# A change to a kernel

A Trainium2 kernel in raw Bass. Each change is traced through the code before it is run; then its result is given, and at the end why.

## The inputs

From the reference program:

~~~python
kernel_name = 'mk_xattn_ffn_d1_seqx_r8_220e33'
~~~

The reference program's inputs, by name, type and shape:

~~~text
x: float32 [8, 256, 256]
ctx_2048: float32 [8, 64, 256]
L0_xattn_Wq: float32 [256, 256]
L0_xattn_bq: float32 [256]
L0_xattn_Wkv: float32 [256, 512]
L0_xattn_bkv: float32 [512]
L0_xattn_Wp: float32 [256, 256]
L0_xattn_bp: float32 [256]
L0_ffn_router_w: float32 [8, 256]
L0_ffn_wg: float32 [8, 256, 256]
L0_ffn_wu: float32 [8, 256, 256]
L0_ffn_wd: float32 [8, 256, 256]
~~~

## The kernel

This version passes the check below. Parts that the changes do not touch are left out, as marked.

~~~python
import concourse.bass as bass
from concourse import mybir
from contextlib import ExitStack
import math
class Signal:
    def __init__(self, sem, per_tile):
        self.sem, self.per_tile = sem, per_tile
    def value(self, tile, nth):
        register, offset = tile
        fixed = self.per_tile * offset + nth
        return fixed if register is None else register * self.per_tile + fixed
def cross_attention_moe(nc, x, ctx_t, wq, wkv, wp, biases, router, w_experts, out):
    fp32, bf16, fp16 = mybir.dt.float32, mybir.dt.bfloat16, mybir.dt.float16
    u8, i16 = mybir.dt.uint8, mybir.dt.int16
# ... lines 15 to 17 left out
    P = 128
    TOKENS, D = x.shape
    KEYS = ctx_t.shape[1]
    EXPERTS = router.shape[2]
    HEADS = 16
    HD = D // HEADS
    DC = D // P
    KC = KEYS // P
    TILES = TOKENS // P
    PAIRS = HEADS // 2
# ... lines 28 to 31 left out
    RING = 4
# ... lines 33 to 46 left out
    out_v = out.rearrange("(t p) c -> t p c", p=P)
    ctx = ExitStack()
    with ctx:
        def sb(name, shape, dt):
            return ctx.enter_context(nc.sbuf_tensor(name, shape, dt))
        def pb(name, shape, dt):
            return ctx.enter_context(nc.psum_tensor(name, shape, dt))
        def sem(name):
            return ctx.enter_context(nc.semaphore(name))
# ... lines 56 to 72 left out
        dn_w = sb("dn_w", [P, DC, EXPERTS, D], bf16)
# ... lines 74 to 79 left out
        ident = sb("ident", [P, P], fp32)
        ident_b = sb("ident_b", [P, P], bf16)
# ... lines 82 to 125 left out
        probs = sb("probs", [P, RING, 2, KEYS], fp16)
        probsT = sb("probsT", [P, RING, 2 * KC, P], fp16)
# ... lines 128 to 131 left out
        x2 = sb("x2", [P, 4, D], fp32)
# ... lines 133 to 137 left out
        lnT2 = sb("lnT2", [P, DC, P], fp32)
# ... lines 139 to 141 left out
        a_q = sb("a_q", [P, D], i16)
        aT = sb("aT", [P, DC, P], i16)
# ... lines 144 to 153 left out
        am = sb("am", [P, DC, EXPERTS, P], bf16)
# ... lines 155 to 157 left out
        h_max = sb("h_max", [P, 1], fp32)
        h_abs = sb("h_abs", [P, 1], fp32)
        h_inv = sb("h_inv", [P, 1], fp32)
# ... lines 161 to 169 stand in the diff
        heads_out = pb("heads_out", [P, 2 * D], fp32)
        front = pb("front", [P, 2 * D], fp32)
        back = pb("back", [P, 2 * D], fp32)
        ffn = pb("ffn", [P, 2 * D], fp32)
        front_b = front[:, :].bitcast(bf16).rearrange("p (n q) -> p n q", q=P)
        back_b = back[:, :].bitcast(bf16).rearrange("p (n q) -> p n q", q=P)
        k_psum_v = scores[0][:, :, :].rearrange("p a (b n) -> p (a b) n", n=D)
# ... lines 177 to 189 left out
        idents_ready = sem("idents_ready")
# ... lines 191 to 207 left out
        reached = {e: sem(f"reached_{e}") for e in ("sp", "pool", "dve")}
# ... lines 209 to 218 left out
        y_out = [sem(f"y_out{i}") for i in range(2)]
# ... lines 220 to 236 left out
        exp_done = signal("exp_done", HEADS)
        probsT_done = [signal(f"probsT_done{i}", 16 * PAIRS // RING) for i in range(RING)]
# ... lines 239 to 244 left out
        x2_done = signal("x2_done")
# ... lines 246 to 250 left out
        lnT2_psum = signal("lnT2_psum")
        lnT2_done = signal("lnT2_done")
        logits_psum = signal("logits_psum")
        a_chain = signal("a_chain", 3)
        a_q_done = signal("a_q_done")
        l_chain = signal("l_chain", 3)
        mask_done = signal("mask_done")
# ... lines 258 to 261 left out
        aT_done = signal("aT_done", 16)
        maskT_psum = signal("maskT_psum")
        maskT_done = signal("maskT_done")
        am_done = signal("am_done", DC)
        gu_psum = signal("gu_psum")
        relu_done = signal("relu_done")
        square_done = signal("square_done")
# ... lines 269 to 278 stand in the diff
        y_part_done = signal("y_part_done")
        K_HALF, V_HALF, QP = slice(0, D), slice(D, 2 * D), slice(2 * D, 4 * D)
        key_banks = [a[:, :].bitcast(bf16).rearrange("p (n q) -> p n q", q=P) for a in (back, ffn, heads_out, back)]
        def shift(tile, by):
            return tile[0], tile[1] + by
        def number(tile):
            return tile[1] if tile[0] is None else None
        def exists(tile):
            return tile[0] is not None or 0 <= tile[1] < TILES
        def unit(tile, pair):
            return shift(tile, pair // PAIRS), pair % PAIRS
        def after(eng, what, tile, nth=None):
            if not exists(tile):
                return
            eng.wait_ge(what.sem, what.value(tile, what.per_tile if nth is None else nth))
        def tile_slot(tile, slots):
            return tile[1] % slots
        def parity(tile):
            return tile[1] % 2
# ... lines 298 to 309 left out
        FOURTH_LAST, THIRD_LAST, NEXT_LAST, LAST = ((None, TILES - 4), (None, TILES - 3), (None, TILES - 2),
                                                    (None, TILES - 1))
        def gate_bank(t):
# ... lines 313 to 318 stand in the diff
            return tile_slot(t, 4)
        def arrived(eng, sems, t):
            p = parity(t)
            fixed = 8 * (t[1] - p) + 16
            eng.wait_ge(sems[p], fixed if t[0] is None else t[0] * 8 + fixed)
# ... lines 324 to 326 left out
        def _(sp):
            def rows(v, t):
                return v[t[1]] if t[0] is None else v[t[0] + t[1]]
            def load(into, done, t):
                sp.dma_start(into[:, parity(t), :], rows(x_v, t)).then_inc(done[parity(t)], 16)
            def load_wkv(half, done):
                sp.dma_start(wkv_sb[:, :, half], wkv.rearrange("(c p) n -> p c n", p=P)[:, :, half]).then_inc(done, 16)
# ... lines 334 to 336 left out
            sp.dma_start(bias_kv[:, :], biases[:, 0:2 * D]).then_inc(got_kv_bias, 16)
            load(x_ln, x_ln_in, (None, 0))
            load_wkv(K_HALF, got_k)
            sp.dma_start(bias_row[:, :], biases[:, QP].broadcast_to([BIAS_ROWS, 2 * D])).then_inc(got_bias, 16)
# ... lines 341 to 347 left out
            sp.dma_start(wp_raw[:, :, :], wp.rearrange("(c p) n -> p c n", p=P)).then_inc(got_wp, 16)
            sp.dma_start(rT[:, :, :], router.rearrange("c p e -> p c e")).then_inc(got_router, 16)
            load(x_res, x_res_in, (None, 0))
            load(x_res, x_res_in, (None, 1))
            for c in range(DC):
                sp.wait_ge(v_int_ready, c + 1)
                sp.dma_start_transpose(V[:, :, c * P:(c + 1) * P], v_i[:, c, :]).then_inc(V_ready, 16)
# ... lines 355 to 358 left out
            def turn_probs(t, pair):
# ... lines 360 to 362 left out
                sp.dma_start_transpose(probsT[:, pair % RING, :, :],
                                       probs[:, pair % RING, :, :].rearrange("p a k -> p (a k)")) \
                    .then_inc(probsT_done[pair % RING].sem, 16)
            def store(t):
                sp_after(y_done, t)
                sp.dma_start(rows(out_v, t), y[:, parity(t), :]).then_inc(y_out[parity(t)], 16)
            def turn_input(t):
                sp_after(a_q_done, t)
                sp_after(am_done, shift(t, -1))
                sp.dma_start_transpose(aT[:, :, :], a_q[:, :]).then_inc(aT_done.sem, 16)
            def turn_hidden(t):
                sp_after(h_q_done, t)
                sp_after(hm_done, shift(t, -1))
                sp.dma_start_transpose(hT[:, :, :], h_q[:, :]).then_inc(hT_done.sem, 16)
            def tile_work(t):
# ... lines 378 to 384 stand in the diff
                    if u == 4 and exists(ffn3):
                        store(ffn3)
                    if u == 4 and exists(ahead3):
                        sp_after(ln1_done, ahead)
                        load(x_ln, x_ln_in, ahead3)
                    if u == 6 and exists(ahead) and number(t) != 0:
                        sp_after(x2_done, back1)
                        load(x_res, x_res_in, ahead)
                    if u == 7 and exists(back1):
                        turn_input(back1)
# ... lines 395 to 405 stand in the diff
            return (n // 2, n % 2) if n < GATES_UPS else (n - GATES_UPS, 2)
        def raw(e, m):
            return w_raw[:, :, e, m, :]
        def made(n):
            e, m = matrix(n)
            return gu_w[:, :, e, m, :] if m < 2 else dn_w[:, :, e, :]
# ... lines 412 to 421 left out
        def part(j, i):
            return k_rep[:, half(i), :, j * HD:(j + 1) * HD].rearrange("p k h d -> p (k h) d")
        @block.scalar
        def _(act):
# ... lines 426 to 439 left out
            def from_psum(psum_ready, done, t, to, bank, func=ACT.Copy):
                after(act, psum_ready, t)
                nc.scalar.activation(to, bank, func).then_inc(done.sem, 1)
# ... lines 443 to 449 left out
            def attention_out(t):
                from_psum(attnT_psum, attnT_done, t, attnT[:, :, :], chunks(back))
            def second_norm_out(t):
                from_psum(lnT2_psum, lnT2_done, t, lnT2[:, :, :], chunks(back))
            def residual_out(t):
                after(act, y_done, shift(t, -4))
                from_psum(proj_psum, x2_done, t, x2[:, x2_slot(t), :], back[:, 0:D])
            def result_out(t):
# ... lines 458 to 464 stand in the diff
                from_psum(maskT_psum, maskT_done, t, maskT[:, tile_slot(t, 4), :, :], mask_bank(t))
            def gate_out(t):
                from_psum(gu_psum, relu_done, t, g_relu[:, :], gate_bank(t)[:, 0:D], ACT.Relu)
                after(act, relu_done, t)
                after(act, h_done, shift(t, -1))
                nc.scalar.activation(g_square[:, :], g_relu[:, :], ACT.Square).then_inc(square_done.sem, 1)
            def exps(t, pair):
                t, pair = unit(t, pair)
# ... lines 473 to 482 left out
                for j in range(2):
                    hd = 2 * pair + j
                    nc.scalar.activation(low[:, j, :, 0], scores[i][:, j, :], ACT.Exp,
                                         bias=nb[:, i, j:j + 1], scale=q_scale[:, parity(t), hd:hd + 1],
                                         accum_out=z[:, parity(t), hd:hd + 1]).then_inc(exp_done.sem, 1)
# ... lines 488 to 491 left out
            def bias_part(row, source):
                nc.scalar.activation(bias3[row:row + 1, :], source[row:row + 1, :], ACT.Copy).then_inc(qp_bias_ready, 1)
# ... lines 494 to 497 left out
            def keys_out(k):
                act.wait_ge(kT_psum, k + 1)
                nc.scalar.activation(kT[:, :, k * P:(k + 1) * P], key_banks[k], ACT.Copy).then_inc(kT_ready, 1)
            act.wait_ge(got_bias, 16)
            nc.scalar.activation(bias_hi[:, :], bias_row[:, :], ACT.Copy).then_inc(qp_bias_chain, 1)
# ... lines 503 to 506 left out
            nc.scalar.activation(bias_mid[:, :], bias_r1[:, :], ACT.Copy).then_inc(qp_bias_chain, 1)
# ... lines 508 to 525 left out
            act.wait_ge(probs_set, RING // 2)
            exps((None, 0), 0)
            first_norm_out((None, 1))
            def tile_work(t):
                ahead, ahead2, ahead3 = shift(t, 1), shift(t, 2), shift(t, 3)
                back1, ffn1, ffn2, ffn3 = shift(t, -1), shift(t, -2), shift(t, -3), shift(t, -4)
                for u in range(PAIRS):
# ... lines 533 to 549 left out
                        if exists(ahead):
                            queries_out(ahead)
# ... lines 552 to 577 stand in the diff
            nc.gpsimd.affine_select(out=ident[:, :], in_=ident[:, :], compare_op=ALU.not_equal, fill=1.0,
                                    base=0, pattern=[[-1, P]], channel_multiplier=1).then_inc(idents_ready, 1)
            nc.gpsimd.memset(k_rep[:, :, :, ROWS:SLOT].rearrange("p k h s -> p (k h) s"), 0.0).then_inc(k_rep_set, 1)
            nc.gpsimd.memset(q_rep[:, :, PARTS, :], 0.0).then_inc(q_rep_set, 1)
            for i in range(RING // 2):
                nc.gpsimd.memset(probs[:, 2 * i:2 * i + 2, :, :], OFFSET).then_inc(probs_set, 1)
            def rstd(t, mv, mv_done, var, v_done, r, done):
                after(pool, mv_done, t)
                nc.gpsimd.tensor_tensor(var[:, :], mv[:, 1:2], eps[:, :], ALU.add).then_inc(v_done.sem, 1)
                after(pool, v_done, t)
                nc.gpsimd.tensor_tensor(r[:, :], var[:, :], minus_half[:, :], ALU.pow).then_inc(done.sem, 1)
            def rounded(t, x, x_ready, nth, inverse, q, q_read, q_done):
# ... lines 590 to 592 left out
                nc.gpsimd.tensor_scalar(q[:, :], x[:, :], inverse[:, :], 1.0, ALU.mult, ALU.mult).then_inc(q_done.sem, 1)
# ... lines 594 to 597 left out
            def bias(t, pair):
                t, pair = unit(t, pair)
# ... lines 600 to 613 left out
            def q_scales(t):
                after(pool, q_chain, t, 2)
                after(pool, exp_done, shift(t, -2))
                for i, scaled in enumerate((q_nscale, q_scale)):
                    nc.gpsimd.tensor_tensor(scaled[:, parity(t), :], q_step[:, :], head_scale[:, i, :],
                                            ALU.mult).then_inc(q_scale_done.sem, 1)
# ... lines 620 to 626 left out
            for i in range(2):
                nc.gpsimd.memset(y[:, i, :], 0.0).then_inc(y_out[i], 16)
# ... lines 629 to 641 left out
            def input_square(t):
                after(pool, a_chain, t, 2)
                nc.gpsimd.tensor_tensor(c1[:, :], a_step[:, :], a_step[:, :], ALU.mult).then_inc(c_chain.sem, 1)
            def hidden_scale(t):
                after(pool, sel_done, t)
                nc.gpsimd.tensor_tensor(c2[:, :], a_step[:, :], sel[:, parity(t), 0:1], ALU.mult) \
                    .then_inc(c_chain.sem, 1)
                after(pool, c_chain, t)
                nc.gpsimd.tensor_tensor(h_scale[:, parity(t), :], c1[:, :], c2[:, :], ALU.mult) \
                    .then_inc(h_scale_done.sem, 1)
            def hidden_rounded(t):
                rounded(t, h, h_chain, 4, h_mul, h_q, hT_done, h_q_done)
            def result_scale(t):
                after(pool, y_part_done, shift(t, -2))
                nc.gpsimd.tensor_tensor(y_scale[:, parity(t), :], h_abs[:, :], sel[:, parity(t), 1:2], ALU.mult) \
                    .then_inc(y_scale_done.sem, 1)
            def result(t):
                after(pool, y_part_done, t)
                after(pool, x2_done, t)
                arrived(pool, y_out, t)
                nc.gpsimd.tensor_tensor(y[:, parity(t), :], y_part[:, :], x2[:, x2_slot(t), :], ALU.add) \
                    .then_inc(y_done.sem, 1)
# ... lines 664 to 668 left out
            def tile_work(t):
                ahead, ahead2, ahead3 = shift(t, 1), shift(t, 2), shift(t, 3)
                back1, ffn1, ffn2, ffn3 = shift(t, -1), shift(t, -2), shift(t, -3), shift(t, -4)
                for u in range(PAIRS):
# ... lines 673 to 699 left out
                            input_rounded(back1)
                    if u == 7:
# ... lines 702 to 724 stand in the diff
            nc.vector.memset(eps[:, :], LN_EPS)
            nc.vector.memset(ident[:, :], 0.0).then_inc(zero_ready, 1)
# ... lines 727 to 732 left out
            nc.vector.memset(minus_off[:, :], -OFFSET)
            for e in range(EXPERTS):
# ... lines 735 to 740 stand in the diff
            def first_aggregate(t):
                after(dve, bn1_done, t)
                carry(dve, "dve")
                nc.vector.bn_aggr(mv1[:, :], bn1[:, :]).then_inc(mv1_done.sem, 1)
            def first_norm(t):
                after(dve, rstd1_done, t)
                after(dve, lnT1_psum, shift(t, -1))
                nc.vector.tensor_scalar(ln1[:, :], x_ln[:, parity(t), :], mv1[:, 0:1], rstd1[:, :],
                                        ALU.subtract, ALU.mult).then_inc(ln1_done.sem, 1)
            def query_steps(t):
# ... lines 751 to 755 left out
                nc.vector.tensor_scalar(q_step[:, :], q_max[:, :], 1.0 / 127.0, S_EPS * math.sqrt(HD),
                                        ALU.mult, ALU.max).then_inc(q_chain.sem, 1)
# ... lines 758 to 760 left out
            def query_scaled(t):
                after(dve, q_chain, t, 3)
                nc.vector.tensor_tensor(by_head(q_s[:, :]), by_head(front[:, 0:D]),
                                        q_inv[:, :].unsqueeze(2).broadcast_to([P, HEADS, HD]),
                                        ALU.mult).then_inc(q_chain.sem, 1)
# ... lines 766 to 771 left out
            def maxima(t, pair):
                t, pair = unit(t, pair)
# ... lines 774 to 780 left out
            def key_max(i):
                dve.wait_ge(k_psum, (i + 1) * KC // 2)
# ... lines 783 to 875 left out
            def sums_inverse(t):
                after(dve, exp_done, t)
                after(dve, attn_done, shift(t, -1))
                nc.vector.reciprocal(rz[:, :], z[:, parity(t), :]).then_inc(rz_done.sem, 1)
# ... lines 880 to 886 left out
            def second_stats(t):
                after(dve, x2_done, t)
                nc.vector.bn_stats(bn2[:, :], x2[:, x2_slot(t), :]).then_inc(bn2_done.sem, 1)
# ... lines 890 to 893 left out
            def second_norm(t):
                after(dve, rstd2_done, t)
                after(dve, lnT2_psum, shift(t, -1))
                nc.vector.tensor_scalar(ln2[:, :], x2[:, x2_slot(t), :], mv2[:, 0:1], rstd2[:, :],
                                        ALU.subtract, ALU.mult).then_inc(ln2_done.sem, 1)
# ... lines 899 to 902 left out
            def input_step(t):
                after(dve, a_chain, t, 1)
                after(dve, h_scale_done, shift(t, -1))
                nc.vector.tensor_scalar(a_step[:, :], a_max[:, :], 1.0 / 127.0, Q_EPS / 127.0,
                                        ALU.mult, ALU.max).then_inc(a_chain.sem, 1)
# ... lines 908 to 910 left out
            def logit_max(t):
                after(dve, logits_psum, t)
                nc.vector.tensor_reduce(l_max[:, :], back[:, 0:EXPERTS], axis=AX.X, op=ALU.max) \
                    .then_inc(l_chain.sem, 1)
            def logit_rank(t):
                after(dve, l_chain, t, 1)
                nc.vector.scalar_tensor_tensor(out=l_rank[:, :], in0=back[:, 0:EXPERTS], scalar=l_max[:, :],
                                               in1=order[:, :], op0=ALU.is_equal, op1=ALU.mult) \
                    .then_inc(l_chain.sem, 1)
            def logit_top(t):
                after(dve, l_chain, t, 2)
                nc.vector.tensor_reduce(l_top[:, :], l_rank[:, :], axis=AX.X, op=ALU.max).then_inc(l_chain.sem, 1)
            def expert_mask(t):
                after(dve, l_chain, t, 3)
                after(dve, maskT_psum, shift(t, -1))
                nc.vector.tensor_scalar(mask[:, :], l_rank[:, :], l_top[:, :], 1.0, ALU.is_equal, ALU.mult) \
                    .then_inc(mask_done.sem, 1)
            def expert_steps(t):
                after(dve, mask_done, t)
                nc.vector.tensor_tensor(sel_t[:, :, :], mask[:, :].unsqueeze(1).broadcast_to([P, 2, EXPERTS]),
                                        tab[:, :, :], ALU.mult).then_inc(sel_chain.sem, 1)
            def expert_select(t):
                after(dve, sel_chain, t)
                nc.vector.tensor_reduce(sel[:, parity(t), :], sel_t[:, :, :], axis=AX.X, op=ALU.add) \
                    .then_inc(sel_done.sem, 1)
            def by_expert(t, c, to, src, src_done, done, free):
# ... lines 937 to 946 stand in the diff
                nc.vector.tensor_tensor(h[:, :], g_square[:, :], gate_bank(t)[:, D:2 * D], ALU.mult) \
                    .then_inc(h_done.sem, 1)
            def hidden_max(t):
                after(dve, h_done, t)
                nc.vector.tensor_reduce(h_max[:, :], h[:, :], axis=AX.X, op=ALU.max, apply_absolute_value=True) \
                    .then_inc(h_chain.sem, 1)
            def hidden_abs(t):
                after(dve, h_chain, t, 1)
                after(dve, h_scale_done, t)
                after(dve, y_scale_done, shift(t, -1))
                nc.vector.tensor_scalar(h_abs[:, :], h_max[:, :], h_scale[:, parity(t), :], Q_EPS,
                                        ALU.mult, ALU.max).then_inc(h_chain.sem, 1)
            def hidden_inverse(t):
                after(dve, h_chain, t, 2)
                nc.vector.reciprocal(h_inv[:, :], h_abs[:, :]).then_inc(h_chain.sem, 1)
            def hidden_factor(t):
                after(dve, h_chain, t, 3)
                nc.vector.tensor_scalar(h_mul[:, :], h_inv[:, :], h_scale[:, parity(t), :], 127.0,
                                        ALU.mult, ALU.mult).then_inc(h_chain.sem, 1)
            def tile_work(t):
                ahead, ahead2, ahead3 = shift(t, 1), shift(t, 2), shift(t, 3)
                back1, ffn1, ffn2, ffn3 = shift(t, -1), shift(t, -2), shift(t, -3), shift(t, -4)
                for u in range(PAIRS):
# ... lines 970 to 972 left out
                    if u == 0:
                        if exists(ffn2):
                            hidden_inverse(ffn2)
                        if exists(ffn1):
                            expert_steps(ffn1)
                        if exists(ffn2):
                            hidden_factor(ffn2)
                        if exists(ffn1):
                            expert_select(ffn1)
# ... lines 982 to 988 stand in the diff
                        if exists(ahead2):
                            first_aggregate(ahead2)
# ... lines 991 to 994 left out
                            query_inverse(ahead)
                    if u == 2:
# ... lines 997 to 1008 stand in the diff
                            second_aggregate(back1)
                        if exists(ahead2):
                            first_norm(ahead2)
                    if u == 5:
# ... lines 1013 to 1025 stand in the diff
                            hidden(ffn1)
                        if exists(back1):
                            logit_rank(back1)
                        if exists(ffn1):
                            hidden_max(ffn1)
# ... lines 1031 to 1033 left out
                        if exists(ffn1):
                            hidden_abs(ffn1)
                    if number(t) == 0 and u == WP_AT:
                        output_rows()
                    if t[0] is None and 8 * t[1] + u == W_FROM - 1:
                        weight_steps()
# ... lines 1040 to 1084 stand in the diff
                nc.tensor.matmul(to, ones_b[:, 0:P], bias3[:, which * D:(which + 1) * D], start=True, stop=False)
            def product(to, lhs, rhs, biased=False):
                for c in range(DC):
                    last = nc.tensor.matmul(to, lhs(c), rhs(c), start=(c == 0 and not biased), stop=(c == DC - 1))
                return last
            def turn_norm(t, bank, ln, done, psum):
                after(pe, done, t)
                for c in range(DC):
                    last = nc.tensor.transpose(bank[:, c * P:(c + 1) * P], ln[:, c * P:(c + 1) * P], ident[:, :])
                last.then_inc(psum.sem, 1)
# ... lines 1095 to 1101 left out
            def turn_queries(t):
# ... lines 1103 to 1105 left out
                for p in range(PAIRS):
                    last = nc.tensor.transpose(front_b[:, p, :],
                                               q_rep[:, 2 * p:2 * p + 2, :, :].rearrange("p h r d -> p (h r d)"),
                                               ident_b[:, :])
                last.then_inc(qT_psum.sem, 1)
            def score(t, pair):
                t, pair = unit(t, pair)
# ... lines 1113 to 1117 left out
                for j in range(2):
                    after(pe, exp_done, before, 2 * b_pair + j + 1)
                    r = slice(j * SLOT, j * SLOT + ROWS)
                    last = nc.tensor.matmul(scores[pair % 2][:, j, :], qT[r, parity(t), pair, :],
                                            kT[r, pair, :], start=True, stop=True)
                last.then_inc(scores_done.sem, 1)
            def values(t, pair):
                t, pair = unit(t, pair)
                if not exists(t):
                    return
                if pair == 0:
                    if number(t) == 0:
# ... lines 1130 to 1136 stand in the diff
                        last = nc.tensor.matmul(heads_out[:, hd * HD:(hd + 1) * HD],
                                                probsT[:, pair % RING, j * KC + k, :],
                                                V[:, k, hd * HD:(hd + 1) * HD], start=False,
                                                stop=(hd == HEADS - 1 and k == KC - 1))
                last.then_inc(pv_done.sem, 1)
# ... lines 1142 to 1150 left out
            for k in range(KC):
                for c in range(DC):
                    last = nc.tensor.matmul(k_psum_v[:, k, :], ctxT[:, c, k * P:(k + 1) * P], wkv_sb[:, c, 0:D],
                                            start=False, stop=(k % 2 == 1 and c == DC - 1))
                last.then_inc(k_psum, 1)
            pe.wait_ge(idents_ready, 2)
# ... lines 1157 to 1168 left out
            def turn_keys(k):
# ... lines 1170 to 1174 left out
                for p in range(PAIRS):
                    last = nc.tensor.transpose(key_banks[k][:, p, :],
                                               k_rep[:, k, 2 * p:2 * p + 2, :].rearrange("p h s -> p (h s)"),
                                               ident_b[:, :])
                last.then_inc(kT_psum, 1)
# ... lines 1180 to 1186 left out
            pe.wait_ge(kT_ready, KC)
# ... lines 1188 to 1192 left out
            FFN_PARTS = 4
            def gate_up(t, part):
                if part == 0:
                    if number(t) == 0:
                        pe.wait_ge(w_ready, GATES_UPS // 2)
                        pe.wait_ge(w_ready_act, GATES_UPS // 2)
                    if number(t) not in (TILES - 2, TILES - 1):
                        after(pe, y_part_done, shift(t, -2))
                each = DC * EXPERTS // FFN_PARTS
                if part * each % EXPERTS == 0:
                    after(pe, am_done, t, part * each // EXPERTS + 1)
                for i in range(part * each, (part + 1) * each):
                    c, e = i // EXPERTS, i % EXPERTS
                    last = nc.tensor.matmul(gate_bank(t), am[:, c, e, :],
                                            gu_w[:, c, e, :, :].rearrange("p a n -> p (a n)"),
                                            start=(i == 0), stop=(i == DC * EXPERTS - 1))
                if part == FFN_PARTS - 1:
                    last.then_inc(gu_psum.sem, 1)
# ... lines 1211 to 1220 left out
            def route(t):
                if number(t) == 0:
                    pe.wait_ge(got_router, 16)
                after(pe, lnT2_done, t)
                product(back[:, 0:EXPERTS], lambda c: lnT2[:, c, :], lambda c: rT[:, c, :]) \
                    .then_inc(logits_psum.sem, 1)
            def spread_mask(t):
                after(pe, mask_done, t)
                for e in range(EXPERTS):
                    last = nc.tensor.transpose(mask_bank(t)[:, e, :], mask[:, e:e + 1].broadcast_to([P, P]),
                                               ident_b[:, :])
                last.then_inc(maskT_psum.sem, 1)
            def down(t, part):
                if part == 0:
# ... lines 1235 to 1242 stand in the diff
                if part * each % EXPERTS == 0:
# ... lines 1244 to 1250 stand in the diff
            def turn_attention(t):
                if number(t) != TILES - 1:
                    after(pe, maskT_done, shift(t, -1))
                turn_norm(t, back, attn, attn_done, attnT_psum)
            def turn_first_norm(t):
                after(pe, qT_done, shift(t, -1))
# ... lines 1257 to 1266 stand in the diff
                            down(ffn3, 3)
                        if exists(back1):
                            turn_attention(back1)
                    if u == 6:
                        if exists(ffn1):
                            gate_up(ffn1, 3)
# ... lines 1273 to 1296 left out
                    if u == 5:
                        if exists(ffn1):
                            gate_up(ffn1, 2)
                        if exists(ahead2):
                            turn_first_norm(ahead2)
                    if u == 6:
# ... lines 1303 to 1309 stand in the diff
                    if t[0] is None and 8 * t[1] + u == W_FROM - 1:
                        pe.wait_ge(w_abs_ready, 3 * ABS_SPLIT)
                        pe.wait_ge(w_abs_ready_dve, 3 * (EXPERTS - ABS_SPLIT))
                        nc.tensor.matmul(ffn[:, 0:3 * EXPERTS], ones[:, :],
# ... lines 1314 to 1346 stand in the diff
    import numpy as np
    import concourse.bacc as bacc
    from concourse.bass_utils import run_bass_kernel_spmd
# ... lines 1350 to 1375 left out
~~~

## The check

Each version is built for the chip and then run in the instruction-level simulator with its race detector on. The run must end, and the outputs must be finite and agree with the reference within bounds. A version can fail by a data race, a semaphore race, a deadlock, NaN or inf, wrong values, a read of memory that it has not written, or a refusal by the build. The simulator fills memory that was never written with NaN and refuses most reads of bytes that still belong to an earlier tile. The race detector takes semaphore waits and drains, with what follows from them, as order. Queue order serves between TensorE's matmuls and transposes, except in the row-tile case below; on another engine it does not order a compute instruction's write after an earlier compute instruction's read, whatever the distance. It also counts as data races, when nothing orders them, two engines on one PSUM bank and 32-partition quadrant, reads included; two matmuls from different row tiles of one tiling mode into one bank and quadrant; and two Pool instructions in which different Q7 cores both read or both write the same 16 partitions, the cores being counted from each operand's start partition. A wait on an engine's compute instruction covers its earlier compute instructions. Most reads of SBUF or PSUM bytes last written under another tensor's name are refused, padding included.

## Change 1, to the kernel above

~~~diff
--- before.py
+++ after.py
@@ -161,9 +161,14 @@
         h_mul = sb("h_mul", [P, 1], fp32)
         y_scale = sb("y_scale", [P, 2, 1], fp32)
         h_q = sb("h_q", [P, D], i16)
-        h_last = sb("h_last", [P, D], bf16)
+        h_int = sb("h_int", [P, D], i16)
+        h_turn = sb("h_turn", [P, 2, D], bf16)
+        a_turn = sb("a_turn", [P, D], bf16)
         hT = sb("hT", [P, DC, P], i16)
+        hT_next = sb("hT_next", [P, DC, P], i16)
         hm = sb("hm", [P, DC, EXPERTS, P], bf16)
+        hm_odd = sb("hm_odd", [P, DC, EXPERTS, P], bf16)
+        ident_h = sb("ident_h", [P, P], fp16)
         y = sb("y", [P, 2, D], fp32)
         y_part = sb("y_part", [P, D], fp32)
         scores = [pb(f"scores{i}", [P, 2, KEYS], fp32) for i in range(2)]
@@ -269,10 +274,16 @@
         h_done = signal("h_done")
         h_chain = signal("h_chain", 4)
         y_scale_done = signal("y_scale_done")
-        h_last_done = sem("h_last_done")
+        h_turn_done = [sem(f"h_turn_done{i}") for i in range(2)]
+        a_turn_done = sem("a_turn_done")
+        last_aT_psum = sem("last_aT_psum")
+        last_probs_psum = sem("last_probs_psum")
+        last_probsT_done = sem("last_probsT_done")
+        last_y_done = sem("last_y_done")
+        h_int_done = sem("h_int_done")
         h_q_done = signal("h_q_done")
         hT_done = signal("hT_done", 16)
-        last_hT_psum = sem("last_hT_psum")
+        turned_hT_psum = [sem(f"turned_hT_psum{i}") for i in range(2)]
         hm_done = signal("hm_done", DC)
         y_psum = signal("y_psum")
         y_done = signal("y_done")
@@ -313,6 +324,19 @@
             if number(t) in (TILES - 2, TILES - 1):
                 return scores[0][:, parity(t), :]
             return ffn[:, :]
+        def is_last(t):
+            return number(t) == TILES - 1
+        def result_bank(t):
+            if number(t) in (TILES - 4, TILES - 2, TILES - 1):
+                return scores[1][:, number(t) // (TILES - 1), 0:D]
+            return ffn[:, 0:D]
+        def masked_hidden(t):
+            return hm_odd if number(t) in (TILES - 3, TILES - 1) else hm
+        def turned_hidden(t):
+            return hT_next if number(t) == TILES - 2 else hT
+        def probs_bank(j):
+            return scores[0][:, j, :].bitcast(fp16).rearrange("p (n q) -> p n q", q=P)[:, 0:KC, :]
+        input_bank = scores[1][:, 1, :].bitcast(bf16).rearrange("p (n q) -> p n q", q=P)
         def mask_bank(t):
             return front_b if number(t) in (TILES - 2, TILES - 1) else back_b
         def x2_slot(t):
@@ -378,7 +402,7 @@
                 ahead, ahead2, ahead3 = shift(t, 1), shift(t, 2), shift(t, 3)
                 back1, ffn1, ffn2, ffn3 = shift(t, -1), shift(t, -2), shift(t, -3), shift(t, -4)
                 for u in range(PAIRS):
-                    if exists(t):
+                    if exists(t) and not (is_last(t) and u == PAIRS - 1):
                         turn_probs(t, u)
                     if u == 1 and exists(ffn2):
                         turn_hidden(ffn2)
@@ -395,11 +419,10 @@
             run(sp, tile_work)
             turn_hidden(THIRD_LAST)
             store(FOURTH_LAST)
-            turn_input(LAST)
-            turn_hidden(NEXT_LAST)
             store(THIRD_LAST)
             store(NEXT_LAST)
-            store(LAST)
+            sp.wait_ge(last_y_done, 1)
+            sp.dma_start(rows(out_v, LAST), y[:, parity(LAST), :]).then_inc(y_out[parity(LAST)], 16)
             for i in range(2):
                 sp.wait_ge(y_out[i], 16 * (TILES // 2 + 1))
         def matrix(n):
@@ -458,7 +481,7 @@
                 after(act, y_psum, t)
                 after(act, y_scale_done, t)
                 after(act, y_done, shift(t, -1))
-                nc.scalar.activation(y_part[:, :], ffn[:, 0:D], ACT.Copy, scale=y_scale[:, parity(t), :]) \
+                nc.scalar.activation(y_part[:, :], result_bank(t), ACT.Copy, scale=y_scale[:, parity(t), :]) \
                     .then_inc(y_part_done.sem, 1)
             def mask_out(t):
                 after(act, hm_done, shift(t, -3))
@@ -552,26 +575,39 @@
                     if u == 5:
                         if exists(ahead2):
                             first_norm_out(ahead2)
+                    if is_last(t) and u == 6:
+                        act.wait_ge(last_probs_psum, 2)
+                        nc.scalar.activation(probsT[:, RING - 1, KC:2 * KC, :], probs_bank(1), ACT.Copy) \
+                            .then_inc(last_probsT_done, 1)
                     if u == 6:
                         if exists(ffn1):
                             gate_out(ffn1)
-                        if exists(back1):
+                        if exists(back1) and not is_last(t):
                             second_norm_out(back1)
             run(act, tile_work)
+            def last_input_out():
+                after(act, am_done, NEXT_LAST)
+                act.wait_ge(last_aT_psum, 1)
+                nc.scalar.activation(aT[:, :, :], input_bank[:, 0:DC, :], ACT.Copy).then_inc(aT_done.sem, 16)
+            def hidden_out(t):
+                if is_last(t):
+                    after(act, hm_done, THIRD_LAST)
+                act.wait_ge(turned_hT_psum[parity(t)], 1)
+                nc.scalar.activation(turned_hidden(t)[:, :, :], front_b[:, 0:DC, :], ACT.Copy).then_inc(hT_done.sem, 16)
             attention_out(LAST)
             mask_out(NEXT_LAST)
             residual_out(LAST)
             result_out(FOURTH_LAST)
+            gate_out(NEXT_LAST)
             second_norm_out(LAST)
-            gate_out(NEXT_LAST)
+            last_input_out()
             mask_out(LAST)
+            after(act, hT_done, THIRD_LAST)
+            hidden_out(NEXT_LAST)
+            gate_out(LAST)
             result_out(THIRD_LAST)
-            gate_out(LAST)
+            hidden_out(LAST)
             result_out(NEXT_LAST)
-            after(act, hm_done, NEXT_LAST)
-            act.wait_ge(last_hT_psum, 1)
-            nc.scalar.activation(hT[:, :, :], front_b[:, 0:DC, :], ACT.Copy).then_inc(hT_done.sem, 16)
-            result_out(LAST)
         @block.gpsimd
         def _(pool):
             pool.wait_ge(zero_ready, 1)
@@ -702,23 +738,24 @@
                         if exists(back1):
                             input_square(back1)
             run(pool, tile_work)
+            hidden_scale(NEXT_LAST)
             hidden_rounded(THIRD_LAST)
             result_scale(THIRD_LAST)
-            hidden_scale(NEXT_LAST)
             second_rstd(LAST)
-            result(FOURTH_LAST)
             input_rounded(LAST)
+            after(pool, a_q_done, LAST)
+            nc.gpsimd.tensor_copy(a_turn[:, :], a_q[:, :]).then_inc(a_turn_done, 1)
             input_square(LAST)
             hidden_rounded(NEXT_LAST)
+            after(pool, h_q_done, NEXT_LAST)
+            nc.gpsimd.tensor_copy(h_turn[:, 0, :], h_q[:, :]).then_inc(h_turn_done[0], 1)
             result_scale(NEXT_LAST)
             hidden_scale(LAST)
+            result(FOURTH_LAST)
             result(THIRD_LAST)
-            hidden_rounded(LAST)
-            after(pool, h_q_done, LAST)
-            nc.gpsimd.tensor_copy(h_last[:, :], h_q[:, :]).then_inc(h_last_done, 1)
+            after(pool, h_chain, LAST, 2)
             result_scale(LAST)
             result(NEXT_LAST)
-            result(LAST)
         @block.vector
         def _(dve):
             nc.vector.memset(ones_b[:, :], 1.0).then_inc(ones_b_ready, 1)
@@ -735,6 +772,7 @@
                 nc.vector.memset(order[:, e:e + 1], float(EXPERTS - e))
             dve.wait_ge(idents_ready, 1)
             nc.vector.tensor_copy(ident_b[:, :], ident[:, :]).then_inc(idents_ready, 1)
+            nc.vector.tensor_copy(ident_h[:, :], ident[:, :]).then_inc(idents_ready, 1)
             def first_stats(t):
                 arrived(dve, x_ln_in, t)
                 nc.vector.bn_stats(bn1[:, :], x_ln[:, parity(t), :]).then_inc(bn1_done.sem, 1)
@@ -937,10 +975,15 @@
                 if c == 0:
                     after(dve, maskT_done, t)
                     after(dve, src_done, t)
-                    after(dve, free, shift(t, -1))
+                    after(dve, *free)
                 nc.vector.tensor_tensor(to[:, c, :, :], maskT[:, tile_slot(t, 4), :, :],
                                         src[:, c, :].unsqueeze(1).broadcast_to([P, EXPERTS, P]),
                                         ALU.mult).then_inc(done.sem, 1)
+            def input_by_expert(t, c):
+                by_expert(t, c, am, aT, aT_done, am_done, (gu_psum, shift(t, -1)))
+            def hidden_by_expert(t, c):
+                drained = shift(t, -1 if number(t) is None or number(t) < TILES - 3 else -2)
+                by_expert(t, c, masked_hidden(t), turned_hidden(t), hT_done, hm_done, (y_psum, drained))
             def hidden(t):
                 after(dve, square_done, t)
                 after(dve, h_q_done, shift(t, -1))
@@ -982,7 +1025,7 @@
                         if exists(ahead2):
                             first_stats(ahead2)
                         if exists(ffn3):
-                            by_expert(ffn3, 1, hm, hT, hT_done, hm_done, y_psum)
+                            hidden_by_expert(ffn3, 1)
                     if u == 1:
                         if exists(back1):
                             sums_inverse(back1)
@@ -997,12 +1040,12 @@
                         if exists(ahead):
                             query_scaled(ahead)
                         if exists(ffn1):
-                            by_expert(ffn1, 0, am, aT, aT_done, am_done, gu_psum)
+                            input_by_expert(ffn1, 0)
                     if u == 3:
                         if exists(ahead):
                             query_rounded(ahead)
                         if exists(ffn1):
-                            by_expert(ffn1, 1, am, aT, aT_done, am_done, gu_psum)
+                            input_by_expert(ffn1, 1)
                     if u == 4:
                         if exists(back1):
                             second_stats(back1)
@@ -1013,13 +1056,13 @@
                         if exists(back1):
                             second_norm(back1)
                         if exists(ffn2):
-                            by_expert(ffn2, 0, hm, hT, hT_done, hm_done, y_psum)
+                            hidden_by_expert(ffn2, 0)
                     if u == 6:
                         if exists(back1):
                             input_max(back1)
                             input_step(back1)
                             input_inverse(back1)
-                    if u == 7:
+                    if u == 7 and not is_last(t):
                         if exists(back1):
                             logit_max(back1)
                         if exists(ffn1):
@@ -1040,45 +1083,69 @@
                     if t[0] is None and 0 <= 8 * t[1] + u - W_FROM - 1 < 3 * EXPERTS // W_EACH:
                         weights_ternary(W_EACH * (8 * t[1] + u - W_FROM - 1))
             run(dve, tile_work)
-            hidden_inverse(THIRD_LAST)
+            def hidden_steps(t):
+                hidden_abs(t)
+                hidden_inverse(t)
+                hidden_factor(t)
+            after(dve, lnT2_psum, NEXT_LAST)
+            nc.vector.tensor_copy(lnT2[:, :, :], back[:, 0:D].rearrange("p (c q) -> p c q", q=P)) \
+                .then_inc(lnT2_done.sem, 1)
+            dve.wait_ge(last_probs_psum, 1)
+            nc.vector.tensor_copy(probsT[:, RING - 1, 0:KC, :], probs_bank(0)).then_inc(last_probsT_done, 1)
+            logit_max(NEXT_LAST)
+            logit_rank(NEXT_LAST)
+            logit_top(NEXT_LAST)
+            expert_mask(NEXT_LAST)
             sums_inverse(LAST)
-            hidden_factor(THIRD_LAST)
-            by_expert(FOURTH_LAST, 1, hm, hT, hT_done, hm_done, y_psum)
+            hidden_by_expert(FOURTH_LAST, 1)
             heads_normalised(LAST)
             expert_steps(NEXT_LAST)
+            hidden(THIRD_LAST)
             expert_select(NEXT_LAST)
-            by_expert(NEXT_LAST, 0, am, aT, aT_done, am_done, gu_psum)
+            hidden_max(THIRD_LAST)
+            hidden_steps(THIRD_LAST)
+            input_by_expert(NEXT_LAST, 0)
+            input_by_expert(NEXT_LAST, 1)
             second_stats(LAST)
             second_aggregate(LAST)
-            by_expert(NEXT_LAST, 1, am, aT, aT_done, am_done, gu_psum)
             second_norm(LAST)
             input_max(LAST)
             input_step(LAST)
             input_inverse(LAST)
-            for c in range(DC):
-                by_expert(THIRD_LAST, c, hm, hT, hT_done, hm_done, y_psum)
+            hidden(NEXT_LAST)
             logit_max(LAST)
             logit_rank(LAST)
+            hidden_max(NEXT_LAST)
             logit_top(LAST)
             expert_mask(LAST)
+            hidden_abs(NEXT_LAST)
             expert_steps(LAST)
+            hidden_inverse(NEXT_LAST)
             expert_select(LAST)
-            hidden(NEXT_LAST)
-            hidden_max(NEXT_LAST)
-            hidden_abs(NEXT_LAST)
-            by_expert(LAST, 0, am, aT, aT_done, am_done, gu_psum)
-            hidden_inverse(NEXT_LAST)
             hidden_factor(NEXT_LAST)
-            by_expert(LAST, 1, am, aT, aT_done, am_done, gu_psum)
-            for c in range(DC):
-                by_expert(NEXT_LAST, c, hm, hT, hT_done, hm_done, y_psum)
+            hidden_by_expert(THIRD_LAST, 0)
+            input_by_expert(LAST, 0)
+            input_by_expert(LAST, 1)
+            hidden_by_expert(THIRD_LAST, 1)
+            hidden_by_expert(NEXT_LAST, 0)
             hidden(LAST)
             hidden_max(LAST)
-            hidden_abs(LAST)
-            hidden_inverse(LAST)
-            hidden_factor(LAST)
-            for c in range(DC):
-                by_expert(LAST, c, hm, hT, hT_done, hm_done, y_psum)
+            hidden_steps(LAST)
+            after(dve, h_chain, LAST, 4)
+            nc.vector.tensor_scalar(h_int[:, :], h[:, :], h_mul[:, :], 1.0, ALU.mult, ALU.mult) \
+                .then_inc(h_int_done, 1)
+            dve.wait_ge(h_int_done, 1)
+            nc.vector.tensor_copy(h_turn[:, 1, :], h_int[:, :]).then_inc(h_turn_done[1], 1)
+            hidden_by_expert(NEXT_LAST, 1)
+            hidden_by_expert(LAST, 0)
+            hidden_by_expert(LAST, 1)
+            after(dve, y_psum, LAST)
+            after(dve, y_scale_done, LAST)
+            after(dve, x2_done, LAST)
+            arrived(dve, y_out, LAST)
+            nc.vector.scalar_tensor_tensor(out=y[:, parity(LAST), :], in0=result_bank(LAST),
+                                           scalar=y_scale[:, parity(LAST), :], in1=x2[:, x2_slot(LAST), :],
+                                           op0=ALU.mult, op1=ALU.add).then_inc(last_y_done, 1)
         @block.tensor
         def _(pe):
             def add_bias(to, which):
@@ -1130,7 +1197,10 @@
                         pe.wait_ge(V_sum_ready, 1)
                     after(pe, attn_done, shift(t, -1))
                     nc.tensor.matmul(heads_out[:, 0:D], minus_off[:, :], V_sum[:, :], start=True, stop=False)
-                after(pe, probsT_done[pair % RING], t, 16 * (pair // RING + 1))
+                if is_last(t) and pair == PAIRS - 1:
+                    pe.wait_ge(last_probsT_done, 2)
+                else:
+                    after(pe, probsT_done[pair % RING], t, 16 * (pair // RING + 1))
                 for j in range(2):
                     hd = 2 * pair + j
                     for k in range(KC):
@@ -1235,8 +1305,12 @@
                     if number(t) == 0:
                         pe.wait_ge(w_ready, 3 * EXPERTS // 2)
                         pe.wait_ge(w_ready_act, 3 * EXPERTS // 2)
-                    if number(t) in (TILES - 3, TILES - 2, TILES - 1):
-                        after(pe, y_part_done, shift(t, -1))
+                    if number(t) in (TILES - 4, TILES - 1):
+                        after(pe, exp_done, LAST)
+                    elif number(t) == TILES - 3:
+                        after(pe, h_done, t)
+                    elif number(t) == TILES - 2:
+                        after(pe, y_part_done, shift(t, -2))
                     else:
                         after(pe, h_done, shift(t, 1))
                 each = DC * EXPERTS // FFN_PARTS
@@ -1244,7 +1318,7 @@
                     after(pe, hm_done, t, part * each // EXPERTS + 1)
                 for i in range(part * each, (part + 1) * each):
                     c, e = i // EXPERTS, i % EXPERTS
-                    last = nc.tensor.matmul(ffn[:, 0:D], hm[:, c, e, :], dn_w[:, c, e, :],
+                    last = nc.tensor.matmul(result_bank(t), masked_hidden(t)[:, c, e, :], dn_w[:, c, e, :],
                                             start=(i == 0), stop=(i == DC * EXPERTS - 1))
                 if part == FFN_PARTS - 1:
                     last.then_inc(y_psum.sem, 1)
@@ -1257,10 +1331,25 @@
                 turn_norm(t, front, ln1, ln1_done, lnT1_psum)
             def turn_second_norm(t):
                 turn_norm(t, back, ln2, ln2_done, lnT2_psum)
+            def turn_last_probs(j):
+                if j == 0:
+                    pe.wait_ge(idents_ready, 3)
+                after(pe, exp_done, LAST, HEADS - 1 + j)
+                for k in range(KC):
+                    last = nc.tensor.transpose(probs_bank(j)[:, k, :], probs[:, RING - 1, j, k * P:(k + 1) * P],
+                                               ident_h[:, :])
+                last.then_inc(last_probs_psum, 1)
+            def turn_ints(bank, ints, psum):
+                for c in range(DC):
+                    last = nc.tensor.transpose(bank[:, c, :], ints[:, c * P:(c + 1) * P], ident_b[:, :])
+                last.then_inc(psum, 1)
             def tile_work(t):
                 ahead, ahead2, ahead3 = shift(t, 1), shift(t, 2), shift(t, 3)
                 back1, ffn1, ffn2, ffn3 = shift(t, -1), shift(t, -2), shift(t, -3), shift(t, -4)
                 for u in range(PAIRS):
+                    if is_last(t) and u == 7:
+                        turn_last_probs(0)
+                        route(NEXT_LAST)
                     score(t, u + 2)
                     if u == 2:
                         if exists(ffn3):
@@ -1303,7 +1392,7 @@
                         if exists(back1):
                             turn_second_norm(back1)
                     if u == 7:
-                        if exists(back1):
+                        if exists(back1) and not is_last(t):
                             route(back1)
                         if exists(ahead2):
                             queries(ahead2, 0)
@@ -1314,33 +1403,39 @@
                                          w_abs[:, :, :].rearrange("p m e -> p (m e)"),
                                          start=True, stop=True).then_inc(w_sum_psum, 1)
             run(pe, tile_work)
+            turn_last_probs(1)
+            down(FOURTH_LAST, 0)
+            down(FOURTH_LAST, 1)
             values(LAST, PAIRS - 2)
             values(LAST, PAIRS - 1)
-            after(pe, mask_done, NEXT_LAST)
+            spread_mask(NEXT_LAST)
             turn_attention(LAST)
-            spread_mask(NEXT_LAST)
-            down(FOURTH_LAST, 0)
-            down(FOURTH_LAST, 1)
+            down(FOURTH_LAST, 2)
             projection(LAST)
-            down(FOURTH_LAST, 2)
             down(FOURTH_LAST, 3)
-            gate_up(NEXT_LAST, 0)
-            gate_up(NEXT_LAST, 1)
+            for part in range(FFN_PARTS):
+                gate_up(NEXT_LAST, part)
             turn_second_norm(LAST)
-            gate_up(NEXT_LAST, 2)
             route(LAST)
-            gate_up(NEXT_LAST, 3)
-            for part in range(FFN_PARTS):
-                down(THIRD_LAST, part)
+            pe.wait_ge(a_turn_done, 1)
+            turn_ints(input_bank, a_turn[:, :], last_aT_psum)
             spread_mask(LAST)
-            for part in range(FFN_PARTS):
-                gate_up(LAST, part)
-            for part in range(FFN_PARTS):
-                down(NEXT_LAST, part)
-            pe.wait_ge(h_last_done, 1)
-            for c in range(DC):
-                last = nc.tensor.transpose(front_b[:, c, :], h_last[:, c * P:(c + 1) * P], ident_b[:, :])
-            last.then_inc(last_hT_psum, 1)
+            down(THIRD_LAST, 0)
+            down(THIRD_LAST, 1)
+            gate_up(LAST, 0)
+            gate_up(LAST, 1)
+            pe.wait_ge(h_turn_done[0], 1)
+            turn_ints(front_b, h_turn[:, 0, :], turned_hT_psum[0])
+            gate_up(LAST, 2)
+            gate_up(LAST, 3)
+            down(THIRD_LAST, 2)
+            down(THIRD_LAST, 3)
+            down(NEXT_LAST, 0)
+            down(NEXT_LAST, 1)
+            pe.wait_ge(h_turn_done[1], 1)
+            turn_ints(front_b, h_turn[:, 1, :], turned_hT_psum[1])
+            down(NEXT_LAST, 2)
+            down(NEXT_LAST, 3)
             for part in range(FFN_PARTS):
                 down(LAST, part)
 def kernel(**inputs):
~~~

### Trace

1. The diff, in order.
- Buffers: `h_last` goes; `h_int`, `h_turn`, `a_turn`, `hT_next`, `hm_odd`, `ident_h` come in.
- Semaphores: per-parity `h_turn_done` and `turned_hT_psum`, plus `a_turn_done`, `last_aT_psum`, `last_probs_psum`, `last_probsT_done`, `last_y_done`, `h_int_done`.
- Helpers: `result_bank` (scores[1] or ffn), `masked_hidden`, `turned_hidden`, `probs_bank`, `input_bank`.
- SP: the last pair's `turn_probs`, `turn_input(LAST)`, `turn_hidden(NEXT_LAST)` and the y_done store of LAST go.
- ACT, Pool, DVE and PE: the tails are reordered; DVE copies `lnT2` for NEXT_LAST and half of the last slot of `probsT`, and computes the last y.
- PE: transposes replace the last DMA transposes; `down` gets new waits.

2. Shapes. `k_psum_v` splits scores[0] into KC pieces of D, so 2·KEYS/D = KEYS/128 and D=256, DC=2. The four `key_banks` give KC=4, KEYS=512. Each `scores[i][:, j, :]` is 2 KiB, one bank; scores take four banks and heads_out, front, back, ffn one each. `probs_bank(j)` is 1024 fp16, 8 blocks, of which 4 are taken. Transposes fp16→fp16 and bf16→bf16 keep their dtype, as the Trainium skill's PSUM page asks for transposes.

3. Last probabilities. Pair 7 uses scores[1] and slot 3; pair 6 uses scores[0]. `turn_last_probs(0)` waits exp_done 15, which covers both exps of pair 6 (13, 14) and pair 7's first. So scores[0] is read out and `probs[:, 3, 0]` is written. j=1 waits 16. Is `probsT` slot 3 still being read for pair 3? That pair's values are issued in the loop before u=7 on the order of the tail (pairs 6 and 7 remain), and `last_probs_psum` covers earlier PE work. The j*KC+k layout matches. `ident_h` is written before the third `idents_ready`, and PE waits 3.

4. Does `act.wait_ge(last_probs_psum, 2)` at u=6 hang? PE reaches `turn_last_probs(1)` after `route(NEXT_LAST)`, which needs `lnT2_done`. That would have come from ACT behind this wait, but the change skips `second_norm_out(back1)` on LAST and DVE copies instead. DVE's u=7 block, which would wait on `square_done`, is skipped. The pair 7 exps must precede the wait; `exps((None, 0), 0)` before the loop implies u+1 at step u, though those lines are left out. No cycle appears.

5. `lnT2_done` now has two incrementers. ACT's increment for LAST needs `turn_second_norm(LAST)`, behind `route(NEXT_LAST)` on PE, so only DVE can meet the earlier wait. DVE overwrites lnT2 after `lnT2_psum` NEXT_LAST, which covers `route(THIRD_LAST)`. Likewise ACT adds 16 to `aT_done` only after am_done NEXT_LAST, and to `hT_done` only after `after(act, hT_done, THIRD_LAST)`. The DMA increments are complete by then.

6. Bank reuse, scores[0].
- gate_up(NEXT_LAST) writes bank 0 after am_done NEXT_LAST, which follows DVE's probs copy.
- gate_up(LAST) writes bank 1 after am_done LAST, which needs ACT's later `last_input_out`.

7. Bank reuse, scores[1].
- Bank 0: FOURTH_LAST waits exp_done LAST; NEXT_LAST waits `y_part_done` of FOURTH_LAST.
- Bank 1: `input_bank` is transposed after exp 16; ACT reads it; down(LAST) needs hm_done LAST, later on DVE than input_by_expert(LAST), which waits for aT_done LAST.
- ffn: down(THIRD_LAST) waits h_done THIRD_LAST, covering both gate reads.
Interleaved accumulation groups lie in different banks.

8. front. spread_mask(LAST) follows gate_up(NEXT_LAST), which implies mask_out(NEXT_LAST). The first `turn_ints(front_b…)` follows gate_up(LAST, 0), implying maskT_done LAST. The second follows down(NEXT_LAST, 0), whose hm_done 1 implies hT_done NEXT_LAST, the ACT read. All ordered.

9. back. spread_mask(NEXT_LAST) now stands before turn_attention(LAST) and waits mask_done, so the dropped explicit wait is replaced and DVE's logit reads are over.

10. hm and hT. hm_odd serves THIRD_LAST and LAST, hm serves FOURTH_LAST and NEXT_LAST; `drained` is t-2 from THIRD_LAST on, so NEXT_LAST waits y_psum of FOURTH_LAST and LAST waits that of THIRD_LAST. hm_done increments keep tile order. hT is overwritten for LAST after hm_done THIRD_LAST; hT_next is fresh.

11. DVE reorder. expert_select(NEXT_LAST) now precedes hidden_abs(THIRD_LAST), which used to wait y_scale_done FOURTH_LAST. Can it overwrite `sel[:, 0]` while Pool's result_scale(FOURTH_LAST) reads it? sums_inverse(LAST) waits all exps of LAST, and these hang on Pool's late `bias` instructions, which cover earlier Pool work. The Pool loop position is left out, but hidden_factor(FOURTH_LAST) runs at u=0. This probably closes. For LAST, hidden_abs(NEXT_LAST) precedes expert_select(LAST) and waits y_scale_done THIRD_LAST.

12. Other overwrites. sel_t: input_step waits h_scale_done of the previous tile before expert_steps, so its reader is finished. g_relu: gu_psum NEXT_LAST comes through am_done, and DVE issued hidden(THIRD_LAST), with its square_done wait, earlier. h, h_max, h_inv and h_mul are freed through h_q_done in `hidden`. h_abs waits y_scale_done.

13. Pool tail. hidden_scale(NEXT_LAST) needs sel_done; DVE gets there after hidden(THIRD_LAST), which needs only h_q_done FOURTH_LAST. result(FOURTH_LAST) comes after hidden_scale(LAST); ACT's result_out(THIRD_LAST) waits for it, but ACT has finished gate_out(NEXT_LAST), last_input_out and mask_out(LAST) first, so sel_done LAST and h_chain NEXT_LAST arrive. result_scale(LAST) waits h_chain 2. No cycle.

14. PE and DVE tail. DVE's hidden_by_expert(NEXT_LAST, 0) needs hidden_out(NEXT_LAST), fed by turn_ints after gate_up(LAST, 1); am_done LAST is earlier on DVE. hidden(LAST) needs gate_up(LAST, 3), ahead of every down(NEXT_LAST). `h_turn_done[1]` comes before hidden_by_expert(NEXT_LAST, 1), while PE asks for it after parts 0 and 1, which need hm_done 1 only. down part 2 follows. No cycle.

15. Last result. `in0` is the one PSUM tensor, with SBUF `in1` and scalar. It waits y_psum, y_scale_done, x2_done and y_out[1] ≥ 8(TILES-2)+16: the initial 16 plus (TILES-2)/2 stores, exactly. `h_int_done` separates the i16 write from its read; the rounding of h follows the old Pool formula.

16. Weighing. No fault is met in the printed lines. The riskiest access is the PE transpose into scores[0], closed by `after(pe, exp_done, LAST, HEADS - 1 + j)` and, for reuse, by am_done. What is left rests on hidden loop positions (steps 4 and 11). The forecast is a pass.

Verdict before the run: it passes the check (chance of passing: 82 in 100).

### Result

The version passed the check. It also gave the right result on a Trainium2 chip.

## Why change 1 passed

A near version failed with a data race:

~~~text
RaceCondition: Single-core race (core 0)
WRITE(h_abs) without proper synchronization with prior op READ(h_abs) which is Pool instruction #503, but this WRITE is only synchronized with Pool instructions through #500.
Prior Instruction I-3004 :  PL TensorTensor wait:S[y_part_done]>=14 out=[dt.float32@y_scale_set+1:[[2, 128], [1, 1]]] in=[dt.float32@h_abs_set:[[1, 128], [1, 1]], dt.float32@sel_set+3:[[4, 128], [1, 1]]] op=AluOpType.mult  update:S[y_scale_done]++1
[cut]
~~~

From that version to this one:

~~~diff
--- before.py
+++ after.py
@@ -754,4 +754,5 @@
             result(FOURTH_LAST)
             result(THIRD_LAST)
+            after(pool, h_chain, LAST, 2)
             result_scale(LAST)
             result(NEXT_LAST)
~~~

The fragile place is Pool's `result_scale(LAST)`, which reads `h_abs`. In the old tail `hidden_rounded(LAST)`, passed `h_chain, 4`, stood before it and so put the read after DVE's `hidden_abs(LAST)`. The change moves that rounding to DVE. `after(pool, h_chain, LAST, 2)` replaces the lost order: the second `h_chain` increment is the one on `hidden_abs`.

The near version differs only by lacking this line. Its message names a Pool TensorTensor behind `y_part_done` >= 14 that reads `h_abs` and `sel_set+3` and writes `y_scale_set+1`. That is `result_scale` for an odd tile with index 15, because the wait is for the tile two earlier. The unsynchronised write is likely DVE's `hidden_abs(LAST)`, whose printed Pool waits are `h_scale_done` of LAST and `y_scale_done` of NEXT_LAST. Both are issued on Pool before `result_scale(LAST)`, which fits order only through #500 against a read at #503.

In that run the read came before the write, so it took an earlier tile's `h_abs`. The rule is the check's: semaphore waits give the order, and neither wait covers the later read. The Trainium skill likewise calls unsynchronised concurrent access to the same memory a real hazard. The passing version also gave the right result on a chip; the near version on a chip is not run.

The trace in hindsight. The forecast was right. Step 13 met the deciding line, "result_scale(LAST) waits h_chain 2", but used it only to rule out a cycle; step 12 closed `h_abs` with "h_abs waits y_scale_done", which orders the write after the previous tile's read and not LAST's read after LAST's write. The final step named another access as riskiest.

Step 13 is false in "which needs only h_q_done FOURTH_LAST": `hidden` also has `after(dve, square_done, t)`.

Steps 4 and 11 rested on left-out loop positions, and step 3's claim about pair 3 also did. The pass settles for the simulator that no deadlock or race comes from them. The values of the DVE rounding in step 15 agreed as well.

To carry over. When a tail moves one consumer of a chain from Pool to DVE, check whether the removed Pool instruction's wait also ordered a later Pool read of the same chain, here `h_abs`, and whether that read now has its own wait.
